# A change to a kernel

A Trainium2 kernel in raw Bass. Each change is traced through the code before it is run; then its result is given, and at the end why.

## The inputs

The reference program's inputs, by name, type and shape:

~~~text
x: float32 [3125, 256]
src: int32 [103125]
dst: int32 [103125]
L0_gnn_Wq: float32 [256, 256]
L0_gnn_Wk: float32 [256, 256]
L0_gnn_Wv: float32 [256, 256]
L0_gnn_ln_g: float32 [256]
L0_gnn_ln_b: float32 [256]
L0_gnn_W1: float32 [256, 1024]
L0_gnn_b1: float32 [1024]
L0_gnn_alpha: float32 [1024]
L0_gnn_W2: float32 [1024, 256]
L0_gnn_b2: float32 [256]
L0_mix_Wqkv: float32 [768, 256]
L0_mix_bqkv: float32 [768]
L0_mix_Wproj: float32 [256, 256]
L0_mix_bproj: float32 [256]
L0_mix_temperature: float32 [1, 8, 1, 1]
L0_ffn_Wr: float32 [256, 8]
L0_ffn_br: float32 [8]
L0_ffn_ln_g: float32 [8, 256]
L0_ffn_ln_b: float32 [8, 256]
L0_ffn_W1: float32 [8, 256, 1024]
L0_ffn_b1: float32 [8, 1024]
L0_ffn_W2: float32 [8, 1024, 256]
L0_ffn_b2: float32 [8, 256]
~~~

## The kernel

This version passes the check below. Parts that the changes do not touch are left out, as marked.

~~~python
from contextlib import ExitStack
import numpy as np
import concourse.bass as bass
from concourse import mybir
F32 = mybir.dt.float32
BF16 = mybir.dt.bfloat16
I32 = mybir.dt.int32
ALU = mybir.AluOpType
ACT = mybir.ActivationFunctionType
AX = mybir.AxisListType
ds = bass.ds
N = 3125
F = 256
FC = F // 128
TP = 125
NT = N // TP
U = 5
HG = 4
DG = F // HG
# ... lines 20 to 33 left out
L = 8
NB = -(-EDGES // L)
NBP = -(-NB // 128)
TILES = -(-(NB - 1 + N) // 128)
N_STEPS = TILES + NT - 1
# ... lines 39 to 43 left out
RING = 4
# ... lines 45 to 49 left out
NEX = 8
HID = 4 * F
HB = HID // 128
MT = 128
# ... lines 54 to 60 left out
EPS = 1e-5
# ... lines 62 to 68 left out
    def __init__(self, eng, sem, base=0):
        self.eng, self.sem, self.base, self.n = eng, sem, base, 0
# ... lines 71 to 74 left out
def bcast(ap, *shape):
    return ap.broadcast_to(list(shape))
def over_tiles(eng, body, n=NT, unroll=U):
    rounds = n // unroll
# ... lines 79 to 87 left out
def wait(eng, sem, value):
    if not isinstance(value, int) or value > 0:
        eng.wait_ge(sem, value)
def psum_turn(u, j):
    return u if j == 0 else u - 1
# ... lines 93 to 100 left out
        for sem in self.held:
            self.nc.gpsimd.sem_clear(sem)
            self.nc.release_semaphore(sem)
    def sb(self, name, shape, dt=F32):
        return self.stack.enter_context(self.nc.sbuf_tensor(name, list(shape), dt))
    def ps(self, name, shape, dt=F32):
        return self.stack.enter_context(self.nc.psum_tensor(name, list(shape), dt))
    def sem(self, name):
        self.held.append(self.nc.alloc_semaphore(name))
        return self.held[-1]
# ... lines 111 to 125 left out
def stage_project(nc, a, t):
    R = 3
    PARTS = (0, 2, 5, 10, 15, 20, NT)
    GROUPS = (0, 2, 5, 15, NT)
    NBX = NBP + 1
    x = t.mix
    with Memory(nc) as s:
        mean, rstd = s.sb("mean", [TP, NT]), s.sb("rstd", [TP, NT])
        wqkv = s.sb("wqkv", [128, FC, 3 * F])
        wst, wpst = s.sb("wst", [128, 6, F]), s.sb("wpst", [128, FC, F])
        st, var = s.sb("st", [TP, NT, 6]), s.sb("var", [TP, NT])
        std, tmp = s.sb("std", [TP, NT]), s.sb("tmp", [TP, 5, NT])
# ... lines 138 to 140 left out
        high, low = (s.sb(n, [128, NBX * L], I32) for n in ("high", "low"))
# ... lines 142 to 151 left out
        count, count_w = s.sb("count", [1, N_STEPS]), s.sb("count_w", [NT, N_STEPS])
        win_end, win_id = s.sb("win_end", [NT, 1]), s.sb("win_id", [NT, 1])
        before, last_tile = s.sb("before", [NT, TILES]), s.sb("last_tile", [NT, 3])
# ... lines 155 to 162 left out
        x_in, c_in, g_in, w_in = s.sems("x_in", len(PARTS) - 1), s.sem("c_in"), s.sem("g_in"), s.sem("w_in")
        edge_in, small_in = s.sem("edge_in"), s.sem("small_in")
        stats_done, var_ready, std_ready, rstd_ready = (s.sem(n) for n in ("stats_done0", "var_ready", "std_ready", "rstd_ready"))
        xn_ready, turned, xnT_ready, kv_made, kv_ready, q_made, q_ready = (
            s.sem("p_" + n) for n in ("xn", "turned", "xnT", "kv_made", "kv", "q_made", "q"))
# ... lines 168 to 175 left out
        block = s.block()
# ... lines 177 to 185 left out
        def _(sp):
# ... lines 187 to 193 left out
            C = NBP * L
# ... lines 195 to 233 left out
        def _(pool):
            pool.memset(zero[:, :], 0.0)
            pool.memset(tail[:, 0:2 * T3C], 0.0)
            pool.memset(tail[:, 2 * T3C:].bitcast(F32), 20000.0).then_inc(fills_ready, 1)
            pool.memset(t.mix.slv_acc[:, :, :, :], 0.0)
            for coef in (t.mix.coef_v, t.mix.coef_n):
                pool.memset(coef[:, :, :, :, :], 0.0)
# ... lines 241 to 391 left out
        def _(act):
# ... lines 393 to 395 left out
            def root(g):
                at = slice(GROUPS[g], GROUPS[g + 1])
                act.wait_ge(var_ready, g + 1)
                act.activation(std[:, at], var[:, at], ACT.Sqrt).then_inc(std_ready, 1)
# ... lines 400 to 404 left out
            def keep_late(i):
                what, b, c = banks[i]
                act.wait_ge(late_turned, i + 1)
                if what == "mix":
                    to, src = t.w_late[:, b, c * 384:(c + 1) * 384], late_ps[:, 0:384]
                else:
                    to, src = t.wproj[:, b, :], late_ps[:, 0:F]
                act.activation(to, src, ACT.Copy).then_inc(late_kept, 1)
            def load_late(u):
# ... lines 414 to 417 left out
                elif u == 5:
                    act.dma_start(t.late_bias[:, 0:2 * F], a["L0_mix_bqkv"][F:3 * F].partition_broadcast(TP)).then_inc(w_in, 16)
                    act.dma_start(t.late_bias[:, 2 * F:3 * F], a["L0_mix_bqkv"][0:F].partition_broadcast(TP)).then_inc(w_in, 16)
                elif u == 6:
                    act.dma_start(t.identb[:, :], a["c_identb"]).then_inc(w_in, 16)
                    act.dma_start(x.pair3[:, :], a["c_pair3"]).then_inc(x.c_in, 16)
                elif u == 7:
                    act.dma_start(x.pair4[:, :], a["c_pair4"]).then_inc(x.c_in, 16)
                    act.dma_start(x.pairT[:, :, :], a["c_pairT"]).then_inc(x.c_in, 16)
# ... lines 427 to 432 stand in the diff
            root(0)
            for u in range(NT):
                load_late(u)
                act.wait_ge(turned, u + 1)
                act.activation(t.xnT[:, u, :], turn_ps[u % 2][:, :, :].rearrange("p k n -> p (k n)"), ACT.Copy).then_inc(xnT_ready, 1)
                if u == 0:
                    root(1)
# ... lines 440 to 450 left out
        def _(pe):
            def turn(u):
                pe.wait_ge(xn_ready, u + 1)
                wait(pe, xnT_ready, u - 1)
                for k in range(FC):
                    last = pe.transpose(turn_ps[u % 2][:, k, :], xn_t[u % R][0:TP, k * 128:(k + 1) * 128], t.ident[0:TP, 0:TP])
                last.then_inc(turned, 1)
# ... lines 458 to 499 left out
        self.arrived, self.src, self.grow, self.factor, self.turn_ps = arrived, src, grow, factor, turn_ps
# ... lines 501 to 571 left out
def stage_edges_and_mix(nc, a, t):
    x = t.mix
    with Memory(nc) as s:
# ... lines 575 to 602 left out
        biased = spare(TP, F)
# ... lines 604 to 633 left out
        y_ps, norm_ps = ([b[:, at:at + FC * TP].rearrange("p (k n) -> p k n", k=FC) for b in y_banks] for at in (0, FC * TP))
# ... lines 635 to 640 left out
        q_ready, q_read, reduced, scored, top_ready, less_ready, exp_ready, val_ready, act_val_ready, folded, folding, sum_ready, part_ready, carrier = (
            s.sem("e_" + n) for n in ("q", "q_read", "reduced", "scored", "top", "less", "exp", "val", "act_val", "folded", "folding", "sum", "part", "carrier"))
        level_split, level_in = s.sem("level_split"), s.sem("level_in")
        c_in, x_in, added, iotas = x.c_in, s.sems("q_x_in", 2), s.sem("added"), s.sem("iotas")
        late_ready, late_read = s.sem("late_ready"), s.sem("late_read")
        ksq_ready, v1_ready, kf_ready, kphi_ready, g_ready, g_kept, g_turned, g_read, slv_ready, slv_read, fixed = (
            s.sem("k_" + n) for n in ("sq", "v1", "f", "phi", "g", "g_kept", "g_turned", "g_read", "slv", "slv_read", "fixed"))
        rs_ready, m_half, m_ready, c_order, coef_ready = (s.sem(n) for n in ("rs_ready", "m_half", "m_ready", "coef_order", "coef_ready"))
        qT_ready, qf_ready, qphi_ready, y_summed, log_ready, inv_ready, y_ready, out_ready, biased_ready = (
            s.sem("q_" + n) for n in ("T2", "f", "phi", "sum", "log", "inv", "y", "out", "biased"))
# ... lines 651 to 655 left out
        block = s.block()
# ... lines 657 to 695 left out
        def _(dve):
# ... lines 697 to 730 left out
            def weigh(n):
                dve.wait_ge(w_ready, n + 1)
                dve.tensor_tensor(val[n % 2][:, :, :, 0:DG],
                                  ring[:, n % RING, 0:L // 2, F:2 * F].rearrange("p s (h d) -> p s h d", h=HG),
                                  bcast(w_ps[n % 2].unsqueeze(3), 128, L // 2, HG, DG), ALU.mult).then_inc(val_ready, 1)
# ... lines 736 to 840 left out
            def onto_x(u):
                dve.wait_ge(x_in[u % 2], 16 * (u // 2 + 1))
                dve.wait_ge(biased_ready, u + 1)
                dve.tensor_tensor(t.x_all[:, u, :], x_tile[u % 2], biased, ALU.add).then_inc(added, 1)
# ... lines 845 to 877 left out
            dve.memset(one_col[:, 1:2], 1.0 / N).then_inc(iotas, 1)
            dve.memset(t.nneg[:, 0:1], 1.0).then_inc(iotas, 1)
# ... lines 880 to 895 stand in the diff
                if now:
                    times_q(n, 0)
# ... lines 898 to 932 left out
        def _(act):
# ... lines 934 to 943 left out
            def exps(n):
# ... lines 945 to 949 left out
                act.activation(act_val[n % 2][:, :, DG, :], less[n % 2][:, L // 2:, :].rearrange("p s h -> p h s"), ACT.Exp,
                               scale=1.0 / float(F) ** 0.5).then_inc(exp_ready, 1)
# ... lines 952 to 996 left out
            def invert(u):
                act.wait_ge(y_summed, u + 1)
                wait(act, y_ready, u)
                for to, of in ((slice(0, 64), slice(64, 128)), (slice(64, 128), slice(0, 64))):
                    act.activation(inv[to, :, :], norm_ps[u % 2][of, :, :], ACT.Ln).then_inc(log_ready, 1)
                act.wait_ge(log_ready, 2 * u + 2)
                act.activation(inv[:, :, :], inv[:, :, :], ACT.Exp, scale=-1.0).then_inc(inv_ready, 1)
# ... lines 1004 to 1112 left out
            def turn(u):
                wait(pe, biased_ready, u - 1)
                for b in range(FC):
                    pe.transpose(qT_ps[:, b, :], q_.unit[u % 2][:, b * 128:(b + 1) * 128], t.ident[0:TP, 0:TP])
                q_.pe_turn(pe, u, t.identb).then_inc(q_.turned, 1)
# ... lines 1118 to 1192 left out
def stage_merge(nc, a, t):
# ... lines 1194 to 1197 left out
    with Memory(nc) as s:
# ... lines 1199 to 1232 left out
        block = s.block()
        @block.sync
        def _(sp):
            f = t.ffn
            for n in range(MR):
                if n % RUN == 0:
                    tile = six(t.step_g, n // RUN, mybir.EngineType.SP, TILES - 1)
# ... lines 1240 to 1245 stand in the diff
                            (f.w2, a["L0_gnn_W2"].rearrange("(k p) n -> p k n", p=128)),
                            (f.wr, a["L0_ffn_Wr"].rearrange("(k p) n -> p k n", p=128))):
                sp.dma_start(ap[:, :, :], src).then_inc(f.w_in, 16)
# ... lines 1249 to 1311 left out
        def _(pool):
            pool.memset(t.ffn.zeros[:, :], 0.0).then_inc(t.ffn.zeros_ready, 1)
            pool.wait_ge(w_ready, 1)
            for n in range(N_STEPS):
                pool.wait_ge(load_in[n % MR], 16 * (n // MR + 1))
                wait(pool, step_ready, n - 2)
                pool.tensor_tensor(scaled[n % 3][:, :].rearrange("p (h d) -> p h d", h=HG),
                                   loaded[:, n % MR, :].rearrange("p (h d) -> p h d", h=HG),
                                   bcast(weights[:, n, :].unsqueeze(2), 128, HG, DG + 1), ALU.mult).then_inc(scaled_ready, 1)
        @block.vector
        def _(dve):
# ... lines 1323 to 1365 left out
            dve.scalar_tensor_tensor(run[:, :, :].rearrange("t h p -> t (h p)"), run[:, :, :].rearrange("t h p -> t (h p)"), -1e20,
                                     m[:, :, :].rearrange("t h p -> t (h p)"), ALU.max, ALU.subtract).then_inc(less_ready, 1)
            dve.tensor_copy(local[:, :], local_ps).then_inc(local_ready, 1)
            dve.wait_ge(cleared, 1)
            for b in range(N_STEPS // RUN):
                window = six(t.step_w, b, mybir.EngineType.DVE, NT - 1)
                for n in range(b * RUN, (b + 1) * RUN):
                    dve.wait_ge(step_ready, n + 1)
# ... lines 1374 to 1400 stand in the diff
    f.zeros_ready, f.zero_out = m.sem("zeros_ready"), m.sem("zero_out")
    return f
def stage_graph_ffn(nc, a, t):
    with Memory(nc) as s:
# ... lines 1405 to 1439 stand in the diff
            sp.dma_start(r.keep[:, :], a["c_keep"][0, :].partition_broadcast(TP)).then_inc(r.c_in, 16)
            sp.dma_start(r.tri[:, :], a["c_tri"]).then_inc(r.c_in, 16)
            sp.dma_start(r.tile_at[:, :], a["c_tile_at"]).then_inc(r.c_in, 16)
            sp.dma_start(r.node[:, :], a["c_win_node"]).then_inc(r.c_in, 16)
            sp.dma_start(r.unused[:, :], a["c_unused"]).then_inc(r.c_in, 16)
            lo = NEX * HB
            sp.dma_start(r.tab_in[0:lo, :], a["L0_ffn_b1"].rearrange("e (b p) -> (e b) p", p=128)).then_inc(r.c_in, 16)
            sp.dma_start(r.tab_in[lo:lo + NEX * FC, :], a["L0_ffn_ln_g"].rearrange("e (k p) -> (e k) p", p=128)).then_inc(r.c_in, 16)
            sp.dma_start(r.tab_in[lo + NEX * FC:, :], a["L0_ffn_ln_b"].rearrange("e (k p) -> (e k) p", p=128)).then_inc(r.c_in, 16)
            for u in range(NT):
                sp.wait_ge(x_ready, u + 1)
                sp.dma_start(t.x_sum[1 + u * TP:1 + (u + 1) * TP, :], t.x_all[:, u, :]).then_inc(t.sum_out, 16)
# ... lines 1452 to 1655 stand in the diff
    r.tile_at, r.unused = m.sb("tile_at", [1, NMT]), m.sb("unused", [128, 1])
    r.tab_in = m.sb("tab_in", [NEX * HB + 2 * NEX * FC, 128])
    r.c_in = m.sem("r_c_in")
    return r
def stage_experts(nc, a, t, out):
    with Memory(nc) as m:
        tile_ex = m.sb("tile_ex", [1, NMT], I32)
        table = m.sb("ex_table", [128, NEX, SW])
        w1 = m.sb("e_w1_all", [128, NEX, FC, HID])
        w2 = m.sb("e_w2_all", [128, NEX, HB, F])
        w_in, b2_in = m.sems("e_w_in", NEX), m.sem("e_b2_in")
# ... lines 1667 to 1672 left out
        with Memory(nc) as s:
            keep, tri, node, tile_at, unused, tab_in = t.route.keep, t.route.tri, t.route.node, t.route.tile_at, t.route.unused, t.route.tab_in
            c_in = t.route.c_in
            top, first = s.sb("top", [TP, NT, NEX]), s.sb("first", [TP, NT])
# ... lines 1677 to 1680 left out
            diff, p2, den = s.sb("diff", [TP, NT]), s.sb("p2", [TP, NT]), s.sb("r_den", [TP, NT])
            tot, upto, at = s.sb("tot", [TP, NEX, NT]), s.sb("upto", [TP, NEX, NT]), s.sb("at", [TP, NEX, NT])
            size, size_i = s.sb("size", [TP, 4, NEX]), s.sb("size_i", [TP, 2, NEX], I32)
# ... lines 1684 to 1697 left out
            dve_order, picked, counted, diff_ready, p2_ready, tab_turned = (
# ... lines 1699 to 1703 left out
            block = s.block()
            @block.sync
            def _(sp):
                sp.wait_ge(t.sum_out, NT * 16)
                sp.wait_ge(t.rows_out, NT * 16)
                for ex in range(RES):
                    load_weights(sp, ex)
                    if ex == 0:
                        sp.dma_start(table[:, :, HB + 2 * FC:], a["L0_ffn_b2"].partition_broadcast(128)).then_inc(b2_in, 16)
# ... lines 1713 to 1745 left out
            def _(dve):
                order = Order(dve, dve_order)
                L = t.logits
# ... lines 1749 to 1827 left out
        with Memory(nc) as s:
# ... lines 1829 to 1903 left out
                def body(n, j, i):
                    if within(n + 2, NMT):
                        prepare(*later(n, j, i, 2))
                    wait(dve, y_out, (n - 1) * 16)
                    wait(dve, y_weighted, n)
                    dve.wait_ge(y_ready, n + 1)
                    dve.tensor_tensor(y[:, :], y_ps[j % 2][:, 0:F], small[j][:, HB + 2 * FC:SW], ALU.add).then_inc(y_read, 1)
                    dve.wait_ge(y_read, n + 1)
                    dve.tensor_scalar(yw[j % 2][:, :], y[:, :], share[:, n, :], None, ALU.mult).then_inc(y_weighted, 1)
# ... lines 1913 to 1917 left out
            def _(act):
                act.preload_act_table(ACT.Gelu)
                def second(n, j, i):
                    ex = act.value_load(tile_ex[0:1, ds(n, 1)], min_val=0, max_val=NEX - 1)
                    act.wait_ge(w_have, ex + 1)
                    wait(act, y_ready, n - 1)
                    act.activation(now2[j % 2][:, :, :].rearrange("p b f -> p (b f)"), w2[:, ex, :, :].rearrange("p b f -> p (b f)"),
                                   ACT.Copy).then_inc(now2_ready, 1)
# ... lines 1926 to 1933 left out
                def body(n, j, i):
                    if within(n + 1, NMT):
                        gelus(*later(n, j, i, 1))
                    if within(n + 2, NMT):
                        second(*later(n, j, i, 2))
# ... lines 1939 to 1943 left out
            def _(pe):
                def turn(n, j, i):
                    pe.wait_ge(x_in[j], i * 16 + 16)
                    for k in range(FC):
                        mm = pe.transpose(turn_ps[j % 2][:, k, :], xr[j][:, k * 128:(k + 1) * 128], t.ident[:, :])
                    mm.then_inc(turned, 1)
                def hidden(n, j, i):
# ... lines 1951 to 1958 left out
                def body(n, j, i):
# ... lines 1960 to 1974 left out
def mix_memory(m):
# ... lines 1976 to 1981 left out
    x.coef_v, x.coef_n = (m.sb(n, [128, 2, 2, HM // 2, DM]) for n in ("coef_v", "coef_n"))
    x.g_norm = m.sb("g_norm", [PB, HM, NPB, DM])
# ... lines 1984 to 1990 stand in the diff
def load_blocks(sp, t, n):
    to, loaded = t.mix.blocks[n % (AHEAD + 1)], t.mix.blocks_in[n % (AHEAD + 1)]
    first = load_step(sp, t.first_block, n, NB - 1)
    sp.dma_start(to[1:128, :], t.t3[ds(first, 127), :]).then_inc(loaded, 16)
    sp.dma_start(to[0:1, :], t.t3[ds(first + T3R, 1), :]).then_inc(loaded, 16)
def build(nc, a, out):
    def dram(name, shape, dt=F32):
        return nc.dram_tensor(name, shape, dt, kind="Internal").ap()
# ... lines 1999 to 2005 left out
        t.ident, t.identb = m.sb("ident", [128, 128]), m.sb("identb", [128, 128], BF16)
        t.ones, t.iota, t.pcol = m.sb("ones", [128, 128]), m.sb("iota", [128, 128]), m.sb("pcol", [128, 1])
        t.logits = m.sb("logits", [TP, NT, NEX])
        t.rows_out, t.sum_out = m.sem("rows_out"), m.sem("sum_out")
        t.route = route_memory(m)
# ... lines 2011 to 2029 left out
            t.work = e.sb("work", [128, HB * TP + U * F])
            t.acc = e.sb("acc", [TP, NT, HG * (DG + 1)])
# ... lines 2032 to 2046 left out
    low = pair.astype(mybir.dt.np(BF16))
# ... lines 2048 to 2076 left out
~~~

## The check

Each version is built for the chip and then run in the instruction-level simulator with its race detector on. The run must end, and the outputs must be finite and agree with the reference within bounds. A version can fail by a data race, a semaphore race, a deadlock, NaN or inf, wrong values, a read of memory that it has not written, or a refusal by the build. The simulator fills memory that was never written with NaN and refuses most reads of bytes that still belong to an earlier tile.

## Change 1, to the kernel above

~~~diff
--- before.py
+++ after.py
@@ -427,6 +427,7 @@
                 elif u == 8:
                     act.dma_start(x.q_factor[:, :], a["L0_mix_temperature"][0, :, 0, 0].partition_broadcast(TP)).then_inc(x.c_in, 16)
                     act.dma_start(x.proj_bias[:, :], a["L0_mix_bproj"].partition_broadcast(TP)).then_inc(x.c_in, 16)
+                    act.dma_start(x.gnn_beta[:, :], a["L0_gnn_ln_b"].partition_broadcast(TP)).then_inc(x.c_in, 16)
                 elif u == 9:
                     for i in range(3):
                         act.dma_start(x.level_own[4 * i:4 * i + 4, :], a["c_ident"][0:4, 0:4]).then_inc(x.c_in, 16)
@@ -880,16 +881,17 @@
             dve.memset(t.nneg[:, TILES + 1:], 1.0).then_inc(iotas, 1)
             dve.memset(off_by[:, 0, :], 1.0).then_inc(iotas, 1)
             dve.tensor_scalar(off_by[:, 1, :], t.iota[0:1, :], -1.0, None, ALU.mult).then_inc(iotas, 1)
-            dve.wait_ge(c_in, 8 * 16)
+            dve.wait_ge(c_in, 9 * 16)
             dve.tensor_scalar(less_place[:, :], t.iota[:, 0:TILES], -128.0, t.pcol[:, :], ALU.mult, ALU.subtract).then_inc(places, 1)
             for n in range(AHEAD + 1):
                 compare(n)
             dve.tensor_copy(x.level_at[:, :].rearrange("p (j n) -> p j n", j=4), bcast(x.level_own[:, :].unsqueeze(2), 12, 4, TP)
                             ).then_inc(fixed, 1)
             dve.tensor_scalar(x.q_factor[:, :], x.q_factor[:, :], SCALE * SCALE, None, ALU.mult).then_inc(fixed, 1)
+            dve.tensor_tensor(x.proj_bias[:, :], x.proj_bias[:, :], x.gnn_beta[:, :], ALU.add).then_inc(fixed, 1)
             for kind in range(2):
                 late(0, kind)
-            dve.wait_ge(fixed, 2)
+            dve.wait_ge(fixed, 3)
             for n in range(TILES + 1):
                 now, old = n < TILES, n > 0
                 mix(n, 0, 0)
@@ -1240,6 +1242,7 @@
                 load_rows(sp, n, tile[n % RUN])
             sp.dma_start(f.cols_in[0:HB, :], a["L0_gnn_b1"].rearrange("(b p) -> b p", p=128)).then_inc(f.small_in, 16)
             sp.dma_start(f.cols_in[HB:2 * HB, :], a["L0_gnn_alpha"].rearrange("(b p) -> b p", p=128)).then_inc(f.small_in, 16)
+            sp.dma_start(f.cols_in[2 * HB:, :], a["L0_gnn_b2"].rearrange("(k p) -> k p", p=128)).then_inc(f.small_in, 16)
             for ap, name in ((f.gamma, "L0_gnn_ln_g"), (f.beta, "L0_gnn_ln_b"), (f.b2, "L0_gnn_b2"), (f.br, "L0_ffn_br")):
                 sp.dma_start(ap[:, :], a[name].partition_broadcast(TP)).then_inc(f.small_in, 16)
             for ap, src in ((f.w1, a["L0_gnn_W1"].rearrange("(k p) n -> p k n", p=128)),
@@ -1374,27 +1377,31 @@
                     wait(dve, step_read, n)
                     at = t.acc[:, window[n % RUN], :]
                     dve.tensor_tensor(at, at, step_ps[n % 3][:, 0:FD], ALU.add).then_inc(step_read, 1)
-def over_pipeline(eng, body):
-    def rounds(i):
-        for j in range(U):
-            def at(d, i=i, j=j):
-                k = j + d
-                tile = i * U + k
-                return (tile, k % U, i + k // U) if not isinstance(tile, int) or 0 <= tile < NT else None
-            body(at)
-    rounds(-1)
-    rounds(0)
-    with eng.Fori(1, NT // U - 1) as i:
-        rounds(i)
-    rounds(NT // U - 1)
-    rounds(NT // U)
+GROUPS = (1, 2, 4, 4, 4, 4, 3, 2, 1)
+MOST = max(GROUPS)
+def group_of(u):
+    at = 0
+    for g, size in enumerate(GROUPS):
+        if u < at + size:
+            return g, u - at, at
+        at += size
+def turned_at(slot):
+    if slot < 0:
+        return [0] if slot == -1 else []
+    if slot >= NT:
+        return []
+    g, i, at = group_of(slot)
+    if g + 1 == len(GROUPS):
+        return []
+    size, first = GROUPS[g + 1], at + GROUPS[g]
+    return list(range(first + i * size // GROUPS[g], first + (i + 1) * size // GROUPS[g]))
 def ffn_memory(m, t):
     f = Shared()
     spare = t.ring[:, :, :, :].rearrange("p r s f -> p (r s f)").rearrange("p (s j f) -> p s j f", j=4, f=F)
     f.w1 = spare[:, 8:10, :, :].rearrange("p s j f -> p (s j f)").rearrange("p (k n) -> p k n", k=FC)
     f.w2 = spare[:, 10:12, :, :].rearrange("p s j f -> p (s j) f")
     f.zeros = spare[:, 12:14, :, :].rearrange("p s j f -> p (s j f)")[:, 0:F]
-    f.cols_in = m.sb("g_cols_in", [2 * HB, 128])
+    f.cols_in = m.sb("g_cols_in", [2 * HB + FC, 128])
     f.gamma, f.beta, f.b2 = m.sb("gamma", [TP, F]), m.sb("beta", [TP, F]), m.sb("g_b2", [TP, F])
     f.wr, f.br = m.sb("wr", [128, FC, NEX]), m.sb("br", [TP, NEX])
     f.small_in, f.w_in, f.xn_in = m.sem("g_small_in"), m.sem("g_w_in"), m.sem("g_xn_in")
@@ -1405,35 +1412,41 @@
         spare = t.ring[:, :, :, :].rearrange("p r s f -> p (r s f)").rearrange("p (s j f) -> p s j f", j=4, f=F)
         f = t.ffn
         w1, w2, cols_in, gamma, beta, b2, wr, br = f.w1, f.w2, f.cols_in, f.gamma, f.beta, f.b2, f.wr, f.br
-        cols = s.sb("g_cols", [128, 2, HB])
-        eps = s.sb("eps", [TP, 1])
-        def slots(name, shape):
-            return [s.sb(f"{name}{j}", shape) for j in range(U)]
-        z = slots("z", [TP, F])
-        s1 = [t.work[0:TP, HB * TP + j * F:HB * TP + (j + 1) * F] for j in range(U)]
-        s0 = [spare[0:TP, 14, i, :] for i in range(4)] + [spare[0:TP, 13, 2, :]]
-        r1 = [spare[0:TP, 15, i, :] for i in range(4)] + [spare[0:TP, 13, 3, :]]
-        hid = [spare[:, i, :, :].rearrange("p j f -> p (j f)")[:, 0:HB * TP].rearrange("p (b n) -> p b n", b=HB) for i in range(U)]
-        branch = [spare[0:TP, U + i // 4, i % 4, :] for i in range(U)]
-        scaled1, plus, scaled2 = (spare[0:TP, U + 1, i, :] for i in (1, 2, 3))
-        fin = spare[0:TP, U + 2, 0, :]
-        r1T, zT = (spare[:, U + 2, i, 0:FC * TP].rearrange("p (k n) -> p k n", k=FC) for i in (1, 2))
-        low = t.work[:, 0:HB * TP].rearrange("p (b n) -> p b n", b=HB)
-        den = slots("den", [TP, 2, HG])
+        cols = s.sb("g_cols", [128, 2 * HB + FC])
+        slope = cols[:, HB:2 * HB]
+        side, side_bias, less_b2 = s.sb("g_side", [128, HB]), s.sb("g_side_bias", [128, HB]), s.sb("g_less_b2", [128, FC])
+        beta_b2, eps = s.sb("g_beta_b2", [TP, F]), s.sb("eps", [TP, 1])
+        def slots(name, shape, n):
+            return [s.sb(f"{name}{j}", shape) for j in range(n)]
+        FRONT, KEPT, BACK = 4, 12, 5
+        branch, s0, z, zT = (slots(n, w, k) for n, w, k in (("g_branch", [TP, F], FRONT), ("g_s0_", [TP, F], FRONT), ("z", [TP, F], BACK),
+                                                            ("g_zT", [128, FC, TP], 2)))
+        den = slots("den", [TP, 2, HG], 6)
+        s1 = [t.work[0:TP, HB * TP + j * F:HB * TP + (j + 1) * F] for j in range(BACK)]
+        r1 = [spare[0:TP, 13 + i // 4, i % 4, :] for i in range(KEPT)]
+        hid = [spare[:, 4 * i:4 * i + 4, :, :].rearrange("p s j f -> p (s j f)")[:, 0:HB * MOST * TP].rearrange("p (b n) -> p b n", b=HB)
+               for i in range(2)]
+        r1T = slots("r1T", [128, FC, MOST * TP], 2)
+        scaled1, scaled2 = slots("g_scaled1_", [TP, F], 2), s.sb("g_scaled2", [TP, F])
         STATS = range(4)
-        st, mv, std, rstd = ([slots(f"{n}{b}", [TP, w]) for b in STATS] for n, w in (("st", 6), ("mv", 2), ("std", 1), ("rstd", 1)))
+        st, mv, std, rstd = ([slots(f"{n}{b}", [TP, w], BACK) for b in STATS] for n, w in (("st", 6), ("mv", 2), ("std", 1), ("rstd", 1)))
+        var_z = slots("var_z", [TP, 1], BACK)
+        h_ps = [s.ps(f"hid_ps{i}", [128, 512]) for i in range(3)]
+        y_ps = [s.ps(f"gy_ps{i}", [TP, 512]) for i in range(2)]
         r1_ps, z_ps = s.ps("r1_ps", [128, FC, TP]), s.ps("z_ps", [128, FC, TP])
-        hid_ps = [s.ps(f"hid_ps{i}", [128, 2, 512]) for i in range(2)]
-        y_ps, logit_ps = s.ps("gy_ps", [TP, F]), s.ps("logit_ps", [TP, NEX])
-        cols_turned, cols_ready, carrier = s.sem("g_cols_turned"), s.sem("g_cols_ready"), s.sem("g_carrier")
-        den_max, den_inv, weighted, s0_ready, scaled1_ready, r1_ready, low_ready, act_ready, plus_ready, s1_ready = (
-            s.sem("g_" + n) for n in ("den_max", "den_inv", "weighted", "s0", "scaled1", "r1", "low", "act", "plus", "s1"))
-        scaled2_ready, fin_ready, x_ready, z_ready, xn_ready, logit_read = (
-            s.sem("g_" + n) for n in ("scaled2", "fin", "x", "z", "xn", "logit_read"))
+        logit_ps = s.ps("logit_ps", [TP, NEX])
+        cols_turned, cols_ready, sides, w2_ready, carrier = (
+            s.sem("g_" + n) for n in ("cols_turned", "cols_ready", "sides", "w2_ready", "carrier"))
+        den_max, den_inv, weighted, s0_ready, scaled1_ready, r1_ready, leaked, s1_ready = (
+            s.sem("g_" + n) for n in ("den_max", "den_inv", "weighted", "s0", "scaled1", "r1", "leaked", "s1"))
+        scaled2_ready, x_ready, z_ready, xn_ready, logit_read = (
+            s.sem("g_" + n) for n in ("scaled2", "x", "z", "xn", "logit_read"))
         counted, var_ready, std_ready, rstd_ready = (s.sems("g_" + n, 4) for n in ("counted", "var", "std", "rstd"))
         r1_turned, r1T_ready, h_ready, biased, y_ready, z_turned, zT_ready, logit_ready = (
             s.sem("g_" + n) for n in ("r1_turned", "r1T", "h", "biased", "y", "z_turned", "zT", "logit"))
         block = s.block()
+        def opens(slot):
+            return 0 <= slot < NT and group_of(slot)[1] == 0
         @block.sync
         def _(sp):
             r = t.route
@@ -1452,204 +1465,264 @@
                 sp.wait_ge(xn_ready, u + 1)
                 sp.dma_start(t.rows[u * TP:(u + 1) * TP, :], t.xn_all[:, u, :]).then_inc(t.rows_out, 16)
             sp.wait_ge(f.zero_out, 16)
+        @block.gpsimd
+        def _(pool):
+            pool.wait_ge(sides, 2)
+            pool.wait_ge(f.w_in, 3 * 16)
+            pool.tensor_tensor(w2[:, :, :], w2[:, :, :], bcast(side[:, :].unsqueeze(2), 128, HB, F), ALU.mult).then_inc(w2_ready, 1)
         @block.vector
         def _(dve):
-            def count(b, tile, src, ready):
-                u, j, _ = tile
+            def count(b, u, src, ready):
                 dve.wait_ge(ready, u + 1)
-                dve.bn_stats(st[b][j][:, :], src).then_inc(counted[b], 1)
-            def join(b, tile):
-                u, j, _ = tile
+                dve.bn_stats(st[b][u % BACK][:, :], src).then_inc(counted[b], 1)
+            def join(b, u):
                 dve.wait_ge(counted[b], u + 1)
                 dve.sem_inc(carrier, 1)
-                dve.bn_aggr(mv[b][j][:, :], st[b][j][:, :]).then_inc(var_ready[b], 1)
-            def invert(b, tile):
-                u, j, _ = tile
+                dve.bn_aggr(mv[b][u % BACK][:, :], st[b][u % BACK][:, :]).then_inc(var_ready[b], 1)
+            def invert(b, u):
                 dve.wait_ge(std_ready[b], u + 1)
-                dve.reciprocal(rstd[b][j][:, :], std[b][j][:, :]).then_inc(rstd_ready[b], 1)
-            def body(at):
-                norm, end, ffn, make, route = at(2), at(-2), at(0), at(-4), at(-5)
-                after, weigh, residual, join_x = at(-1), at(5), at(3), at(-3)
-                if ffn:
-                    u, j, _ = ffn
-                    dve.wait_ge(biased, u + 1)
-                    dve.scalar_tensor_tensor(low[:, :, :], hid[j][:, :, :], 0.0, bcast(cols[:, 1, :].unsqueeze(2), 128, HB, TP),
-                                             ALU.min, ALU.mult).then_inc(low_ready, 1)
-                if make:
-                    invert(2, make)
-                if route:
-                    invert(3, route)
-                if ffn:
-                    u, j, _ = ffn
-                    dve.wait_ge(low_ready, u + 1)
-                    dve.scalar_tensor_tensor(hid[j][:, :, :], hid[j][:, :, :], 0.0, low[:, :, :], ALU.max, ALU.add
-                                             ).then_inc(act_ready, 1)
-                if make:
-                    u, j, _ = make
-                    dve.wait_ge(rstd_ready[2], u + 1)
-                    dve.tensor_scalar(z[j][:, :], t.x_all[:, u, :], mv[2][j][:, 0:1], rstd[2][j][:, :], ALU.subtract,
-                                      ALU.mult).then_inc(z_ready, 1)
-                if route:
-                    u, j, _ = route
-                    dve.wait_ge(rstd_ready[3], u + 1)
-                    dve.tensor_scalar(t.xn_all[:, u, :], z[j][:, :], mv[3][j][:, 0:1], rstd[3][j][:, :], ALU.subtract,
-                                      ALU.mult).then_inc(xn_ready, 1)
-                if norm:
-                    u, j, _ = norm
-                    invert(0, norm)
-                    dve.scalar_tensor_tensor(scaled1[:, :], s0[j][:, :], mv[0][j][:, 0:1], gamma[:, :], ALU.subtract,
-                                             ALU.mult).then_inc(scaled1_ready, 1)
-                if end:
-                    u, j, _ = end
-                    invert(1, end)
-                    dve.scalar_tensor_tensor(scaled2[:, :], s1[j][:, :], mv[1][j][:, 0:1], gamma[:, :], ALU.subtract,
-                                             ALU.mult).then_inc(scaled2_ready, 1)
-                if norm:
-                    u, j, _ = norm
-                    dve.wait_ge(rstd_ready[0], u + 1)
-                    dve.wait_ge(scaled1_ready, u + 1)
-                    dve.scalar_tensor_tensor(r1[j][:, :], scaled1[:, :], rstd[0][j][:, :], beta[:, :], ALU.mult,
-                                             ALU.add).then_inc(r1_ready, 1)
-                if end:
-                    u, j, _ = end
-                    dve.wait_ge(rstd_ready[1], u + 1)
-                    dve.wait_ge(scaled2_ready, u + 1)
-                    dve.scalar_tensor_tensor(fin[:, :], scaled2[:, :], rstd[1][j][:, :], beta[:, :], ALU.mult,
-                                             ALU.add).then_inc(fin_ready, 1)
-                if after:
-                    u, j, _ = after
-                    dve.wait_ge(y_ready, u + 1)
-                    dve.tensor_tensor(plus[:, :], y_ps[:, :], b2[:, :], ALU.add).then_inc(plus_ready, 1)
-                if end:
-                    u, j, _ = end
-                    dve.wait_ge(fin_ready, u + 1)
-                    dve.tensor_tensor(t.x_all[:, u, :], t.x_all[:, u, :], fin[:, :], ALU.add).then_inc(x_ready, 1)
-                if make:
-                    count(3, make, z[make[1]][:, :], z_ready)
-                if after:
-                    u, j, _ = after
-                    dve.wait_ge(plus_ready, u + 1)
-                    dve.tensor_tensor(s1[j][:, :], plus[:, :], r1[j][:, :], ALU.add).then_inc(s1_ready, 1)
-                if make:
-                    join(3, make)
-                if weigh:
-                    u, j, _ = weigh
-                    dve.tensor_scalar(den[j][:, 0, :], t.acc[:, u, :].rearrange("p (h d) -> p h d", h=HG)[:, :, DG], 1e-30, None, ALU.max).then_inc(den_max, 1)
-                if after:
-                    count(1, after, s1[after[1]][:, :], s1_ready)
-                if weigh:
-                    u, j, _ = weigh
-                    dve.wait_ge(den_max, u + 1)
-                    dve.reciprocal(den[j][:, 1, :], den[j][:, 0, :]).then_inc(den_inv, 1)
-                if after:
-                    join(1, after)
-                if join_x:
-                    u, j, _ = join_x
-                    dve.wait_ge(x_ready, u + 1)
-                    dve.sem_inc(carrier, 1)
-                    dve.bn_stats(st[2][j][:, :], t.x_all[:, u, :]).then_inc(counted[2], 1)
-                if residual:
-                    u, j, i = residual
-                    dve.wait_ge(weighted, u + 1)
-                    dve.tensor_tensor(s0[j][:, :], branch[j][:, :], t.xn_all[:, u, :], ALU.add).then_inc(s0_ready, 1)
-                if join_x:
-                    join(2, join_x)
-                if residual:
-                    count(0, residual, s0[residual[1]][:, :], s0_ready)
-                if route:
-                    u, j, _ = route
-                    dve.wait_ge(logit_ready, u + 1)
-                    dve.tensor_tensor(t.logits[:, u, :], logit_ps[:, :], br[:, :], ALU.add).then_inc(logit_read, 1)
-                if residual:
-                    join(0, residual)
-            dve.wait_ge(f.small_in, 6 * 16)
+                dve.reciprocal(rstd[b][u % BACK][:, :], std[b][u % BACK][:, :]).then_inc(rstd_ready[b], 1)
+            def weigh(u):
+                dve.tensor_scalar(den[u % 6][:, 0, :], t.acc[:, u, :].rearrange("p (h d) -> p h d", h=HG)[:, :, DG], 1e-30, None,
+                                  ALU.max).then_inc(den_max, 1)
+                dve.wait_ge(den_max, u + 1)
+                dve.reciprocal(den[u % 6][:, 1, :], den[u % 6][:, 0, :]).then_inc(den_inv, 1)
+            def residual(u):
+                dve.wait_ge(weighted, u + 1)
+                dve.tensor_tensor(s0[u % FRONT][:, :], branch[u % FRONT][:, :], t.xn_all[:, u, :], ALU.add).then_inc(s0_ready, 1)
+                count(0, u, s0[u % FRONT][:, :], s0_ready)
+                join(0, u)
+            def norm(u):
+                dve.wait_ge(std_ready[0], u + 1)
+                wait(dve, r1_ready, u - 1)
+                dve.scalar_tensor_tensor(scaled1[u % 2][:, :], s0[u % FRONT][:, :], mv[0][u % BACK][:, 0:1], gamma[:, :], ALU.subtract,
+                                         ALU.mult).then_inc(scaled1_ready, 1)
+                invert(0, u)
+                dve.wait_ge(rstd_ready[0], u + 1)
+                dve.wait_ge(scaled1_ready, u + 1)
+                dve.scalar_tensor_tensor(r1[u % KEPT], scaled1[u % 2][:, :], rstd[0][u % BACK][:, :], beta_b2[:, :], ALU.mult,
+                                         ALU.add).then_inc(r1_ready, 1)
+            def leak(slot, b):
+                g, _, at = group_of(slot)
+                cols_ = slice(0, GROUPS[g] * TP)
+                dve.wait_ge(biased, g * HB + b + 1)
+                dve.scalar_tensor_tensor(hid[g % 2][:, b, cols_], hid[g % 2][:, b, cols_], slope[:, b:b + 1], hid[g % 2][:, b, cols_],
+                                         ALU.mult, ALU.max).then_inc(leaked, 1)
+            def after(u):
+                dve.wait_ge(y_ready, u + 1)
+                dve.tensor_tensor(s1[u % BACK], y_ps[u % 2][:, 0:F], r1[u % KEPT], ALU.add).then_inc(s1_ready, 1)
+            def centre(u):
+                dve.wait_ge(s1_ready, u + 1)
+                dve.scalar_tensor_tensor(scaled2[:, :], s1[u % BACK], mv[1][u % BACK][:, 0:1], gamma[:, :], ALU.subtract,
+                                         ALU.mult).then_inc(scaled2_ready, 1)
+            def onto_x(u):
+                dve.wait_ge(rstd_ready[1], u + 1)
+                dve.wait_ge(scaled2_ready, u + 1)
+                dve.scalar_tensor_tensor(t.x_all[:, u, :], scaled2[:, :], rstd[1][u % BACK][:, :], t.x_all[:, u, :], ALU.mult,
+                                         ALU.add).then_inc(x_ready, 1)
+            def make(u):
+                dve.wait_ge(rstd_ready[2], u + 1)
+                dve.tensor_scalar(z[u % BACK][:, :], t.x_all[:, u, :], mv[2][u % BACK][:, 0:1], rstd[2][u % BACK][:, :], ALU.subtract,
+                                  ALU.mult).then_inc(z_ready, 1)
+            def spread_of_z(u):
+                dve.scalar_tensor_tensor(var_z[u % BACK][:, :], rstd[2][u % BACK][:, :], rstd[2][u % BACK][:, :], mv[2][u % BACK][:, 1:2],
+                                         ALU.mult, ALU.mult).then_inc(var_ready[3], 1)
+            def route(u):
+                dve.wait_ge(rstd_ready[3], u + 1)
+                dve.tensor_scalar(t.xn_all[:, u, :], z[u % BACK][:, :], rstd[3][u % BACK][:, :], None, ALU.mult).then_inc(xn_ready, 1)
+            def keep_logits(u):
+                dve.wait_ge(logit_ready, u + 1)
+                dve.tensor_tensor(t.logits[:, u, :], logit_ps[:, :], br[:, :], ALU.add).then_inc(logit_read, 1)
+            def tile(u):
+                return 0 <= u < NT
+            def slot(n):
+                first = opens(n)
+                if tile(n - 2):
+                    invert(1, n - 2)
+                if tile(n - 1):
+                    after(n - 1)
+                if tile(n - 2):
+                    centre(n - 2)
+                if tile(n - 1):
+                    count(1, n - 1, s1[(n - 1) % BACK], s1_ready)
+                if tile(n - 2):
+                    onto_x(n - 2)
+                if tile(n - 1):
+                    join(1, n - 1)
+                if first:
+                    leak(n, 0)
+                if tile(n - 3):
+                    invert(2, n - 3)
+                if tile(n - 2):
+                    count(2, n - 2, t.x_all[:, n - 2, :], x_ready)
+                if tile(n - 3):
+                    make(n - 3)
+                    spread_of_z(n - 3)
+                if first:
+                    leak(n, 1)
+                if tile(n - 4):
+                    invert(3, n - 4)
+                if tile(n - 2):
+                    join(2, n - 2)
+                if tile(n - 4):
+                    route(n - 4)
+                if first:
+                    leak(n, 2)
+                if tile(n - 5):
+                    keep_logits(n - 5)
+                for u in turned_at(n + 1):
+                    norm(u)
+                if first:
+                    leak(n, 3)
+                for u in turned_at(n + 2):
+                    residual(u)
+                if first:
+                    leak(n, 4)
+                for u in turned_at(n + 3):
+                    weigh(u)
+                if first:
+                    leak(n, 5)
+                    leak(n, 6)
+                    leak(n, 7)
+            dve.wait_ge(f.small_in, 7 * 16)
+            dve.memset(eps[:, :], EPS)
+            dve.tensor_tensor(beta_b2[:, :], beta[:, :], b2[:, :], ALU.add).then_inc(sides, 1)
+            dve.wait_ge(cols_turned, 1)
+            dve.tensor_copy(cols[:, :], z_ps[:, 0, 0:2 * HB + FC]).then_inc(cols_ready, 1)
+            dve.wait_ge(cols_ready, 1)
+            dve.tensor_scalar(side[:, :], slope, 1.0, 2.0, ALU.is_le, ALU.mult).then_inc(cols_ready, 1)
+            dve.tensor_scalar(less_b2[:, :], cols[:, 2 * HB:], -1.0, None, ALU.mult).then_inc(cols_ready, 1)
+            dve.wait_ge(cols_ready, 3)
+            dve.tensor_scalar(side[:, :], side[:, :], -1.0, None, ALU.add).then_inc(sides, 1)
+            dve.wait_ge(sides, 2)
+            dve.tensor_tensor(side_bias[:, :], side[:, :], cols[:, 0:HB], ALU.mult).then_inc(sides, 1)
             dve.wait_ge(f.xn_in, 2 * U * 16)
-            dve.memset(eps[:, :], EPS)
-            dve.wait_ge(cols_turned, 1)
-            dve.tensor_copy(cols[:, :, :], z_ps[:, 0, 0:2 * HB].rearrange("p (c b) -> p c b", c=2)).then_inc(cols_ready, 1)
-            dve.wait_ge(cols_ready, 1)
-            over_pipeline(dve, body)
+            for n in range(-4, NT + 5):
+                slot(n)
         @block.scalar
         def _(act):
             act.preload_act_table(ACT.Sqrt)
-            def root(b, tile):
-                if tile:
-                    u, j, _ = tile
+            def root(b, u):
+                if 0 <= u < NT:
                     act.wait_ge(var_ready[b], u + 1)
-                    act.activation(std[b][j][:, :], mv[b][j][:, 1:2], ACT.Sqrt, bias=eps[:, :]).then_inc(std_ready[b], 1)
-            def body(at):
-                if at(-5):
-                    u, j, _ = at(-5)
-                    act.wait_ge(z_turned, u + 1)
-                    act.activation(zT[:, :, :], z_ps[:, :, :], ACT.Copy).then_inc(zT_ready, 1)
-                if at(4):
-                    u, j, _ = at(4)
-                    act.wait_ge(den_inv, u + 1)
-                    for h in range(HG):
-                        one = act.activation(branch[j][:, h * DG:(h + 1) * DG], t.acc[:, u, h * (DG + 1):h * (DG + 1) + DG], ACT.Copy,
-                                             scale=den[j][:, 1, h:h + 1])
-                    one.then_inc(weighted, 1)
-                if at(1):
-                    u, j, i = at(1)
-                    act.wait_ge(h_ready, u + 1)
-                    for b in range(HB):
-                        one = act.activation(hid[j][:, b, :], hid_ps[j % 2][:, b // 4, (b % 4) * TP:(b % 4 + 1) * TP],
-                                             ACT.Identity, bias=cols[:, 0, b:b + 1])
-                    one.then_inc(biased, 1)
-                if at(2):
-                    u, j, _ = at(2)
-                    act.wait_ge(r1_turned, u + 1)
-                    act.activation(r1T[:, :, :], r1_ps[:, :, :], ACT.Copy).then_inc(r1T_ready, 1)
-                root(3, at(-4))
-                root(1, at(-1))
-                root(2, at(-3))
-                root(0, at(3))
-            over_pipeline(act, body)
+                    var = var_z[u % BACK][:, :] if b == 3 else mv[b][u % BACK][:, 1:2]
+                    act.activation(std[b][u % BACK][:, :], var, ACT.Sqrt, bias=eps[:, :]).then_inc(std_ready[b], 1)
+            def weigh(u):
+                act.wait_ge(den_inv, u + 1)
+                wait(act, s0_ready, u - FRONT + 1)
+                for h in range(HG):
+                    one = act.activation(branch[u % FRONT][:, h * DG:(h + 1) * DG], t.acc[:, u, h * (DG + 1):h * (DG + 1) + DG], ACT.Copy,
+                                         scale=den[u % 6][:, 1, h:h + 1])
+                one.then_inc(weighted, 1)
+            def bias(slot, b):
+                g, _, at = group_of(slot)
+                cols_ = slice(0, GROUPS[g] * TP)
+                act.wait_ge(h_ready, g * HB + b + 1)
+                if b == 0:
+                    wait(act, y_ready, at - GROUPS[g - 1] if g else 0)
+                act.activation(hid[g % 2][:, b, cols_], h_ps[(g * HB + b) % 3][:, cols_], ACT.Identity, bias=side_bias[:, b:b + 1],
+                               scale=side[:, b:b + 1]).then_inc(biased, 1)
+            def keep_r1(u):
+                g, i, at = group_of(u)
+                act.wait_ge(r1_turned, u + 1)
+                wait(act, h_ready, (g - 1) * HB)
+                for k in range(FC):
+                    one = act.activation(r1T[g % 2][:, k, i * TP:(i + 1) * TP], r1_ps[:, k, :], ACT.Identity, bias=less_b2[:, k:k + 1])
+                one.then_inc(r1T_ready, 1)
+            def keep_z(u):
+                act.wait_ge(z_turned, u + 1)
+                act.activation(zT[u % 2][:, :, :], z_ps[:, :, :], ACT.Copy).then_inc(zT_ready, 1)
+            act.wait_ge(sides, 3)
+            for n in range(-4, NT + 5):
+                first, turned = opens(n), turned_at(n)
+                if first:
+                    bias(n, 0)
+                    bias(n, 1)
+                root(1, n - 1)
+                if first:
+                    bias(n, 2)
+                root(2, n - 2)
+                if first:
+                    bias(n, 3)
+                for u in turned[0:1]:
+                    keep_r1(u)
+                root(3, n - 3)
+                if first:
+                    bias(n, 4)
+                for u in turned_at(n + 2):
+                    weigh(u)
+                if first:
+                    bias(n, 5)
+                    bias(n, 6)
+                    bias(n, 7)
+                if 0 <= n - 4 < NT:
+                    keep_z(n - 4)
+                for u in turned[1:2]:
+                    keep_r1(u)
+                for u in turned_at(n + 2):
+                    root(0, u)
         @block.tensor
         def _(pe):
-            pe.wait_ge(f.small_in, 6 * 16)
-            pe.transpose(z_ps[:, 0, 0:2 * HB], cols_in[:, :], t.ident[0:2 * HB, 0:2 * HB]).then_inc(cols_turned, 1)
+            pe.wait_ge(f.small_in, 7 * 16)
+            pe.transpose(z_ps[:, 0, 0:2 * HB + FC], cols_in[:, :], t.ident[0:2 * HB + FC, 0:2 * HB + FC]).then_inc(cols_turned, 1)
             pe.wait_ge(cols_ready, 1)
             pe.wait_ge(f.w_in, 3 * 16)
-            def body(at):
-                if at(-5):
-                    u, j, _ = at(-5)
-                    pe.wait_ge(z_ready, u + 1)
-                    wait(pe, zT_ready, u)
-                    for k in range(FC):
-                        mm = pe.transpose(z_ps[:, k, :], z[j][:, k * 128:(k + 1) * 128], t.ident[0:TP, 0:TP])
-                    mm.then_inc(z_turned, 1)
-                if at(1):
-                    u, j, _ = at(1)
-                    pe.wait_ge(r1T_ready, u + 1)
-                    wait(pe, biased, psum_turn(u, j))
-                    for b in range(HB):
-                        for k in range(FC):
-                            mm = pe.matmul(hid_ps[j % 2][:, b // 4, (b % 4) * TP:(b % 4 + 1) * TP], w1[:, k, b * 128:(b + 1) * 128],
-                                           r1T[:, k, :], start=(k == 0), stop=(k == FC - 1))
-                    mm.then_inc(h_ready, 1)
-                if at(-5):
-                    u, j, _ = at(-5)
-                    pe.wait_ge(zT_ready, u + 1)
-                    wait(pe, logit_read, u)
-                    for k in range(FC):
-                        mm = pe.matmul(logit_ps[:, :], zT[:, k, :], wr[:, k, :], start=(k == 0), stop=(k == FC - 1))
-                    mm.then_inc(logit_ready, 1)
-                if at(2):
-                    u, j, _ = at(2)
-                    pe.wait_ge(r1_ready, u + 1)
-                    wait(pe, r1T_ready, u)
-                    for k in range(FC):
-                        mm = pe.transpose(r1_ps[:, k, :], r1[j][:, k * 128:(k + 1) * 128], t.ident[0:TP, 0:TP])
-                    mm.then_inc(r1_turned, 1)
-                if at(0):
-                    u, j, _ = at(0)
-                    pe.wait_ge(act_ready, u + 1)
-                    wait(pe, plus_ready, u)
-                    for b in range(HB):
-                        mm = pe.matmul(y_ps[:, :], hid[j][:, b, :], w2[:, b, :], start=(b == 0), stop=(b == HB - 1))
-                    mm.then_inc(y_ready, 1)
-            over_pipeline(pe, body)
+            def turn(u):
+                pe.wait_ge(r1_ready, u + 1)
+                wait(pe, r1T_ready, u)
+                for k in range(FC):
+                    mm = pe.transpose(r1_ps[:, k, :], r1[u % KEPT][:, k * 128:(k + 1) * 128], t.ident[0:TP, 0:TP])
+                mm.then_inc(r1_turned, 1)
+            def hidden(slot, b):
+                g, _, at = group_of(slot)
+                cols_ = slice(0, GROUPS[g] * TP)
+                if b == 0:
+                    pe.wait_ge(r1T_ready, at + GROUPS[g])
+                wait(pe, biased, g * HB + b - 2)
+                for k in range(FC):
+                    mm = pe.matmul(h_ps[(g * HB + b) % 3][:, cols_], w1[:, k, b * 128:(b + 1) * 128], r1T[g % 2][:, k, cols_],
+                                   start=(k == 0), stop=(k == FC - 1))
+                mm.then_inc(h_ready, 1)
+            def second(u):
+                g, i, at = group_of(u)
+                wait(pe, s1_ready, u - 1)
+                if u == 0:
+                    pe.wait_ge(w2_ready, 1)
+                for b in range(HB):
+                    if i == 0:
+                        pe.wait_ge(leaked, g * HB + b + 1)
+                    mm = pe.matmul(y_ps[u % 2][:, 0:F], hid[g % 2][:, b, i * TP:(i + 1) * TP], w2[:, b, :], start=(b == 0), stop=(b == HB - 1))
+                mm.then_inc(y_ready, 1)
+            def turn_z(u):
+                pe.wait_ge(z_ready, u + 1)
+                wait(pe, zT_ready, u)
+                for k in range(FC):
+                    mm = pe.transpose(z_ps[:, k, :], z[u % BACK][:, k * 128:(k + 1) * 128], t.ident[0:TP, 0:TP])
+                mm.then_inc(z_turned, 1)
+            def logits(u):
+                pe.wait_ge(zT_ready, u + 1)
+                wait(pe, logit_read, u)
+                for k in range(FC):
+                    mm = pe.matmul(logit_ps[:, :], zT[u % 2][:, k, :], wr[:, k, :], start=(k == 0), stop=(k == FC - 1))
+                mm.then_inc(logit_ready, 1)
+            for n in range(-1, NT + 4):
+                first, turned = opens(n), turned_at(n)
+                if first:
+                    for b in range(4):
+                        hidden(n, b)
+                for u in turned[0:1]:
+                    turn(u)
+                if first:
+                    for b in range(4, HB):
+                        hidden(n, b)
+                if 0 <= n - 4 < NT:
+                    turn_z(n - 4)
+                if 0 <= n < NT:
+                    second(n)
+                if 0 <= n - 4 < NT:
+                    logits(n - 4)
+                for u in turned[1:2]:
+                    turn(u)
 def route_memory(m):
     r = Shared()
     r.keep, r.tri, r.node = m.sb("keep", [TP, NEX * NT]), m.sb("tri", [TP, TP]), m.sb("node", [TP, NT])
@@ -1984,7 +2057,7 @@
     x.level_own = m.sb("level_own", [12, 4])
     x.level_at, x.level_3 = m.sb("level_at", [12, 4 * TP], BF16), m.sb("level_3", [12, 128], BF16)
     x.k_factor, x.q_factor = m.sb("k_factor", [TP, HM]), m.sb("q_factor", [TP, HM])
-    x.proj_bias = m.sb("proj_bias", [TP, F])
+    x.proj_bias, x.gnn_beta = m.sb("proj_bias", [TP, F]), m.sb("gnn_beta", [TP, F])
     x.blocks = [m.sb(f"blocks{i}", [128, T3W], BF16) for i in range(AHEAD + 1)]
     x.blocks_in, x.c_in = m.sems("blocks_in", AHEAD + 1), m.sem("mixc_in")
     return x
~~~

### Trace

1. The hunks.
- `load_late`: a ninth DMA on `x.c_in`, into `x.gnn_beta`.
- Edge stage: `c_in` wait 8 to 9, an in-place add into `x.proj_bias`, `fixed` 2 to 3.
- Merge stage: `L0_gnn_b2` into `f.cols_in[2*HB:]` on `f.small_in`.
- `over_pipeline` removed; `GROUPS`, `group_of`, `turned_at` added; `cols_in` has 18 rows.
- Graph FFN: new SBUF lists, eight PSUM tensors, a Pool multiply of `w2`, the vector, scalar and tensor bodies rewritten by slot.
- `mix_memory`: `gnn_beta` allocated.

2. `c_in`. Printed increments: u=6 one, u=7 two, u=8 two (now three), u=9 three in a loop. That was 8 and is 9, matching `dve.wait_ge(c_in, 9 * 16)`, the full total, so no partial DMA count is trusted. Other waits on `c_in` may stand in left-out lines and cannot be judged. `fixed` takes a third DVE increment, and the add precedes `dve.wait_ge(fixed, 3)`, as does every mix step on that queue.

3. Does moving the layer-norm beta keep the value? Formerly `fin = scaled2*rstd + beta` was added to `x_all`. Now `onto_x` adds only `scaled2*rstd`, while `t.x_all` comes from `x_tile + biased`. Whether `biased` takes `proj_bias` once is in a left-out line; its name and the shape [TP, F] agree. No printed reader uses `x_all` between those stages, so the sum is the same.

4. `small_in`: two plus one plus four DMAs make 7, and both waits say `7 * 16`. `cols_in` is 2*8+2 = 18 rows, the transpose uses an 18 by 18 identity, and the copy takes `0:2 * HB + FC`. Consistent.

5. PReLU algebra. `side` is (slope <= 1)*2 - 1. For slope <= 1, max(slope*h, h) is the PReLU. For slope > 1 the input is negated, max gives the negative of min(slope*h, h), and `w2*side` restores the sign. `side_bias` is side*b1, with scale `side`, so ACT yields side*(h+b1). `r1` holds beta+b2; `r1T` subtracts b2 through `less_b2`; `s1 = y + r1` keeps b2 once. Finite and equal up to rounding.

6. `var_z` = rstd²·var, the variance of z, whose mean is zero; ACT takes sqrt(var_z + eps). `route` therefore needs no mean. Equal to the former norm.

7. Setup order. `sides`: `beta_b2` 1, `side` 2, `side_bias` 3, all on DVE. `cols_ready`: copy 1, `side` first form and `less_b2` make 3, awaited before the in-place `side`. Each same-engine read after write there has its wait, which the Trainium skill's VectorE page requires. Pool waits for `sides` 2 and all of `w_in`; PE `second(0)` waits for `w2_ready`. ACT waits for `sides` 3, which also covers `less_b2` and `eps`, issued earlier on DVE.

8. Schedule by hand. GROUPS sums to 25. `turned_at`: -1→[0], 0→[1,2], 1→[3,4], 2→[5,6], 3→[7], ..., 14→[18], 15→[], 16→[19], 17→[20], 18→[21], 19→[], 20→[22], 21→[23], 22→[], 23→[24], 24→[]. Every tile appears once, in order, at most two per slot, so `turned[0:1]` and `[1:2]` suffice. Does the first tile get everything? DVE weighs 0 at n=-4; ACT weighs and DVE adds it at -3; `norm` at -2; PE turns and ACT keeps it at -1; group 0 opens at 0. At the end DVE reaches n=29, `keep_logits(24)`; PE reaches 28, `logits(24)`.

9. Deadlock within slot n=3 (group 2, at=3, four tiles). PE `hidden(3,0)` needs `r1T_ready` 7: tile 6 was kept by ACT in slot 2. `hidden(3,3)` needs `biased` 17, bias(3,0), first in ACT's slot. ACT `root(1,2)` needs `join(1,2)`, which DVE reaches before leak 0; its `after(2)` needs PE's `second(2)` of slot 2. ACT `root(2,1)` needs `join(2,1)`, after leaks 0 and 1, already biased. `keep_r1(7)` needs PE's `turn(7)`, whose `r1` was made in DVE slot 2. `root(3,0)` needs `spread_of_z(0)`, ahead of leak 1. DVE `residual` needs ACT `weigh`, which follows bias 4 and uses `den_inv` of the slot before. `hidden(3,7)` needs `biased` 21, bias 4. `second(3)` needs leak 7, which needs only biases ahead of it. No cycle.

10. Can a two-tile slot block? In slot 1 ACT's `keep_r1(4)` waits for PE's last `turn(4)`, after `second(1)` and `logits`. `second(1)` needs leak 7 of slot 1, behind `residual(7)`, whose ACT `weigh(7)` precedes `keep_r1(4)`. `root(0,7)` comes after and nothing earlier needs it. At a middle slot, n=9, `logits(5)` needs `keep_z(5)`, issued by ACT after bias, and `logit_read` 5 from `keep_logits(4)`, ahead of leak 3. It advances.

11. Buffer reuse. `h_ps`: bank m reused after `biased` m-2, so bias m-3 has finished. `y_ps[u%2]` waits `s1_ready` u-1, so `after(u-2)` has read it. `hid[g%2]`: `y_ready >= at - GROUPS[g-1]`, exactly all tiles of group g-2. `r1T[g%2]`: `h_ready >= (g-1)*HB`, the last hidden of g-2. `zT[u%2]`: `keep_z(u)` follows `turn_z(u)`, issued behind `logits(u-2)`; the skill's TensorE page says matmuls complete in program order.

12. Longer rings. `r1` holds 12: `norm(u)` in slot n runs with u at most n+5, and tile n-1 is already consumed, so u-12 is free. `den` holds 6: before `weigh(u)` DVE has passed residuals for all earlier tiles up to the preceding slot, hence ACT's `weighted`. `s0` and `branch` hold 4, with `s0_ready` u-3 and norms preceding. `z` holds 5: `keep_logits(n-8)` passed in slot n-3, before `make(n-3)` in slot n. Does `route` read `z` without waiting `z_ready`? Its `rstd_ready[3]` rests on ACT's `std`, hence on `spread_of_z`, issued after `make` on DVE. Ordered.

13. Memory. Spare rows: `hid` 0-7 (4000 of 4096 elements each), `w1` 8-9, `w2` 10-11, zeros at row 12 j=0, `r1` rows 13-15. No overlap, including the zeros DMA still being read. PSUM: 3+2+1+1+1 banks; the old set, with `hid_ps` of two banks placed behind 1000-byte tensors, filled 2+4+1+1, so eight still fit. SBUF grows about 22 KiB; the total cannot be formed.

14. Operands. The DVE takes at most one PSUM tensor input per instruction: `after` and `keep_logits` each have one. Pool's multiply is SBUF only. Matmul width is at most 500 fp32. ACT scale and bias are [128,1]. All legal.

15. Weighing. No printed line gives a fault. The riskiest new access is the in-place reuse of `hid[g%2]`, closed by `wait(act, y_ready, at - GROUPS[g - 1] if g else 0)`. What remains is unseen: SBUF space and other `c_in` or `proj_bias` users. The forecast is a pass.

Verdict before the run: it passes the check (chance of passing: 80 in 100).

### Result

The version passed the check.

## Why change 1 passed

A near version failed with a data race:

~~~text
RaceCondition: Single-core race (core 0)
WRITE(g_scaled1) without proper synchronization with prior op READ(g_scaled1) which is DVE instruction #2655, but this WRITE is only synchronized with DVE instructions through #2654.
[cut]
~~~

From that version to this one:

~~~diff
--- before.py
+++ after.py
@@ -1428,5 +1428,5 @@
                for i in range(2)]
         r1T = slots("r1T", [128, FC, MOST * TP], 2)
-        scaled1, scaled2 = s.sb("g_scaled1", [TP, F]), s.sb("g_scaled2", [TP, F])
+        scaled1, scaled2 = slots("g_scaled1_", [TP, F], 2), s.sb("g_scaled2", [TP, F])
         STATS = range(4)
         st, mv, std, rstd = ([slots(f"{n}{b}", [TP, w], BACK) for b in STATS] for n, w in (("st", 6), ("mv", 2), ("std", 1), ("rstd", 1)))
@@ -1495,10 +1495,11 @@
             def norm(u):
                 dve.wait_ge(std_ready[0], u + 1)
-                dve.scalar_tensor_tensor(scaled1[:, :], s0[u % FRONT][:, :], mv[0][u % BACK][:, 0:1], gamma[:, :], ALU.subtract,
+                wait(dve, r1_ready, u - 1)
+                dve.scalar_tensor_tensor(scaled1[u % 2][:, :], s0[u % FRONT][:, :], mv[0][u % BACK][:, 0:1], gamma[:, :], ALU.subtract,
                                          ALU.mult).then_inc(scaled1_ready, 1)
                 invert(0, u)
                 dve.wait_ge(rstd_ready[0], u + 1)
                 dve.wait_ge(scaled1_ready, u + 1)
-                dve.scalar_tensor_tensor(r1[u % KEPT], scaled1[:, :], rstd[0][u % BACK][:, :], beta_b2[:, :], ALU.mult,
+                dve.scalar_tensor_tensor(r1[u % KEPT], scaled1[u % 2][:, :], rstd[0][u % BACK][:, :], beta_b2[:, :], ALU.mult,
                                          ALU.add).then_inc(r1_ready, 1)
             def leak(slot, b):
~~~

The easiest place to break was `scaled1`, a short-lived DVE buffer written and read inside `norm`. `turned_at(0)` gives [1, 2] and `turned_at(1)` gives [3, 4], so one slot can run two norms back to back. With one buffer, `norm(u)` overwrites what `norm(u-1)` has just read, and none of the printed waits in between (`std_ready[0]`) says that read is finished.

The near version's message fits this: the write to `g_scaled1` is ordered only through DVE #2654, while the read is #2655. Likely #2654 is the `reciprocal` in `invert` and #2655 the final step into `r1`; the message does not name the tiles. The rule, from the message, is that issue order on DVE alone does not order a write behind an earlier read.

The second buffer in this version closes it. `scaled1[u % 2]` makes the previous reader `norm(u-2)`, and `wait(dve, r1_ready, u - 1)` holds until tiles 0 to u-2 have completed theirs: an exact match.

`scaled2` may stay single. `centre` runs once per slot, and in the slot before, `count(2, n - 2, t.x_all[:, n - 2, :], x_ready)` has already waited for the `onto_x` that read it.

On a chip. No chip run of this version is shown, and a pass in the simulator leaves that open.

The trace in hindsight. The forecast was right, but no step examined the reuse of `scaled1` or `scaled2`; the pass rested on steps 8 to 12, and the buffer that had just failed was missed.

False in step 10: "after `second(1)` and `logits`": in slot 1, n-4 is -3, so no logits run. Also "issued by ACT after bias" and "ahead of leak 3" for n=9: group 3 opens at 7 and group 4 at 11, so slot 9 has neither. False in step 2: the mix steps do not precede `dve.wait_ge(fixed, 3)`; they are issued after it. False in step 14: not every ACT scale and bias is [128,1], since `eps` and the `den` scale have TP = 125 partitions. The conclusions stand.

Step 3 rested on left-out lines for `biased`, step 2 for other `c_in` users, and step 13 left the SBUF total open; the pass settles these for the simulator. Step 12 closes `route` on its wait for `rstd_ready[3]`, which rests on `spread_of_z`, issued after `make`; the pass shows only that the checker accepts it.

To carry over. When a pipelined loop starts running one stage for two tiles in a slot, check each single scratch buffer of that stage for a wait on its previous reader's completion, same engine included, and match the buffer count to the tile that wait covers.
